# First full version of a pre-layernorm graph-attention layer in direct Bass: normalisation and projection, fp16 hi/lo split, masked aggregation, epilogue

A Trainium2 kernel in raw Bass, reviewed for correctness before it was run.

## The reference

~~~python
import numpy as np
import jax
import jax.numpy as jnp
def _softmax(x, axis=-1):
    return jax.nn.softmax(x, axis=axis)
def _gelu(x):
    return jax.nn.gelu(x, approximate=True)
def _silu(x):
    return jax.nn.silu(x)
def _sigmoid(x):
    return jax.nn.sigmoid(x)
def _layernorm(x, axis=-1, eps=1e-5):
    m = jnp.mean(x, axis=axis, keepdims=True)
    v = jnp.var(x, axis=axis, keepdims=True)
    return (x - m) / jnp.sqrt(v + eps)
def _scatter_add(tgt, idx, src, axis=0):
    return tgt.at[idx].add(src)
def _segment_sum(src, seg, n):
    return jax.ops.segment_sum(src, seg, n)
kernel_name = 'mk_adj_preln_d1_adj_256_28811c'
def setup_inputs(seed: int = 0):
    np.random.seed(seed)
    _w = jnp.asarray
    def _rec_inputs():
        import jax
        import jax.numpy as jnp
        _gk = jax.random.key(seed)
        x = -0.0005207 + 1.001 * jax.random.normal(jax.random.fold_in(_gk, 1), (8192, 256), jnp.float32)
        _w = (1.0 + jnp.arange(8192, dtype=jnp.float32)) ** -0.5
        _w = _w / _w.mean()
        _pij = jnp.clip(0.000488281 * _w[:, None] * _w[None, :], 0.0, 1.0)
        _a = jax.random.uniform(jax.random.fold_in(_gk, 2), (8192, 8192)) < _pij
        adj = _a.astype(jnp.int32)
        return x, adj
    x, adj = _rec_inputs()
    def _L0_gnn_setup():
        import jax, jax.numpy as jnp
        import numpy as np
        N, IN_DIM, OUT_DIM = (8192, 256, 256)
        NEG_INF = -1000000000.0
        key = jax.random.key(seed)
        k1, k2, k3, k4 = jax.random.split(key, 4)
        X = jax.random.normal(k1, (N, IN_DIM), dtype=jnp.float32)
        A = jax.random.randint(k2, (N, N), 0, 2).astype(jnp.int32)
        W_fc = jax.random.normal(k3, (IN_DIM, OUT_DIM), dtype=jnp.float32) * (1.0 / np.sqrt(IN_DIM))
        b_fc = jnp.zeros((OUT_DIM,), dtype=jnp.float32)
        w_att = jax.random.normal(k4, (2 * OUT_DIM,), dtype=jnp.float32) * (1.0 / np.sqrt(2 * OUT_DIM))
        b_att = jnp.zeros((), dtype=jnp.float32)
        return {'X': X, 'A': A, 'W_fc': W_fc, 'b_fc': b_fc, 'w_att': w_att, 'b_att': b_att}
    _L0_gnn_all = _L0_gnn_setup()
    _L0_gnn_in = {k: v for k, v in _L0_gnn_all.items() if k in ('W_fc', 'b_fc', 'w_att', 'b_att', )}
    del _L0_gnn_all
    return {
        "x": x,
        "adj": adj,
        "L0_gnn_W_fc": _L0_gnn_in["W_fc"],
        "L0_gnn_b_fc": _L0_gnn_in["b_fc"],
        "L0_gnn_w_att": _L0_gnn_in["w_att"],
        "L0_gnn_b_att": _L0_gnn_in["b_att"],
    }
def reference(x, adj, L0_gnn_W_fc, L0_gnn_b_fc, L0_gnn_w_att, L0_gnn_b_att):
    import jax
    import jax.numpy as jnp
    def _L0_gnn_ref(X, A, W_fc, b_fc, w_att, b_att):
        import jax, jax.numpy as jnp
        import numpy as np
        N, IN_DIM, OUT_DIM = (8192, 256, 256)
        NEG_INF = -1000000000.0
        H = X @ W_fc + b_fc
        d = H.shape[1]
        s_src = H @ w_att[:d]
        s_dst = H @ w_att[d:]
        scores = s_src[:, None] + s_dst[None, :] + b_att
        scores = jnp.where(A > 0, scores, jnp.float32(NEG_INF))
        alpha = jax.nn.softmax(scores, axis=1)
        return alpha @ H
    h = jnp.maximum(_layernorm(x, axis=-1), 0.0)
    x = x + _L0_gnn_ref(h, adj, L0_gnn_W_fc, L0_gnn_b_fc, L0_gnn_w_att, L0_gnn_b_att)
    return x
_drawn_inputs = setup_inputs
def setup_inputs(seed=0):
    import zlib
    import numpy as np
    out = dict(_drawn_inputs(seed))
    spreads = {'L0_gnn_b_fc': (0.0, 0.1)}
    factors = {}
    for name, (base, spread) in spreads.items():
        noise = np.random.default_rng([zlib.crc32(name.encode()), seed]).standard_normal(out[name].shape)
        drawn = base * np.exp(spread * noise) if base else spread * noise
        out[name] = jnp.asarray(drawn.astype(out[name].dtype))
    for name, factor in factors.items():
        out[name] = (out[name] * factor).astype(out[name].dtype)
    return out
~~~

## The kernel

A first version; none has passed the check yet.

The kernel computes x plus graph attention over relu(layernorm(x)). It drops the source score, which cancels in the row softmax, and replaces the softmax by a masked weighted sum of exp(s_dst - max) divided by its own count column. Weighted rows are scaled under a proven bound and split into two fp16 halves stored over the fp32 rows, so the 8192 x 8192 aggregation runs as fp16 matmuls at near-fp32 accuracy. Five engine programs with hand-placed semaphores pipeline adjacency load, mask, PE transpose, evacuation, matmul and epilogue, and rows without neighbours take the mean of H.

~~~python
from contextlib import ExitStack
import concourse.bass as bass
from concourse import mybir
ALU = mybir.AluOpType
ACT = mybir.ActivationFunctionType
AX = mybir.AxisListType
F32, F16, I32 = mybir.dt.float32, mybir.dt.float16, mybir.dt.int32
P = 128
N = 8192
D = 256
NT = N // P
KH = D // P
LN_EPS = 1e-5
NV = D + 1
NE = D + 2
GT = 4
NG = NT // GT
CW = 2048
CB = CW // P
CPT = N // CW
NC = NT * CPT
PAIR = 2 * CPT
RAW, MSK, ATR = 4, 4, 8
AHEAD = 3
LAG = 2
SPLIT = 4
LO_SCALE = 2048.0
TOP = 32768.0
TINY = 1e-20
RSTD_STEPS = 5
EPI_STEPS = 5
def build(nc, x, adj, w_fc, b_fc, w_att, out):
    with ExitStack() as ctx:
        def sb(name, shape, dt=F32):
            return ctx.enter_context(nc.sbuf_tensor(name, shape, dt))
        def sem(name):
            return ctx.enter_context(nc.semaphore(name))
        h_ext = sb("h_ext", [P, NT, NE])
        raw = sb("raw", [P, RAW, CW], I32)
        mask = sb("mask", [P, MSK, CW], F16)
        at = sb("at", [P, ATR, CW], F16)
        x_in = sb("x_in", [P, 2, GT, D])
        stats = sb("stats", [P, GT, 6])
        mean_var = sb("mean_var", [P, 2, GT, 2])
        std = sb("std", [P, 2, GT])
        rstd = sb("rstd", [P, GT])
        var_eps = sb("var_eps", [P, GT])
        newton = sb("newton", [P, GT])
        y = sb("y", [P, 2, GT, D])
        y_t = sb("y_t", [P, 2, D])
        w_ext = sb("w_ext", [P, KH, NE])
        w_sq = sb("w_sq", [P, KH, D])
        wa_b = sb("wa_b", [P, 2 * D])
        b_ext = sb("b_ext", [P, NE])
        w_prod = sb("w_prod", [P, 2, KH + 1, D])
        ident = sb("ident", [P, P])
        ident16 = sb("ident16", [P, P], F16)
        ones_n = sb("ones_n", [P, P])
        eps = sb("eps", [P, 1])
        h_part = sb("h_part", [P, GT, NE])
        h_sum = sb("h_sum", [P, D])
        h_mean = sb("h_mean", [P, D])
        w_norm_sq = sb("w_norm_sq", [P, 1])
        w_norm = sb("w_norm", [P, 1])
        b_max = sb("b_max", [P, 1])
        h_bound = sb("h_bound", [P, 1])
        inv_bound = sb("inv_bound", [P, 1])
        e_scale = sb("e_scale", [P, 1])
        s_max = sb("s_max", [P, 1])
        m_all = sb("m_all", [P, 1])
        neg_m = sb("neg_m", [P, 1])
        e = sb("e", [P, NT])
        es = sb("es", [P, NT])
        prod = sb("prod", [P, SPLIT, NV])
        rest = sb("rest", [P, SPLIT, NV])
        x_res = sb("x_res", [P, 2, D])
        lo_sum = sb("lo_sum", [P, NV])
        total = sb("total", [P, NV])
        den = sb("den", [P, 1])
        rden = sb("rden", [P, 1])
        lonely = sb("lonely", [P, 1])
        base = sb("base", [P, D])
        y_out = sb("y_out", [P, 2, D])
        tp = ctx.enter_context(nc.psum_tensor("tp", [P, 2, CW], F16))
        acc = ctx.enter_context(nc.psum_tensor("acc", [P, 2, 2, 512], F32))
        parts = h_ext[:].rearrange("p t c -> p (t c)").bitcast(F16).rearrange("p (t h c) -> p t h c", h=2, c=NE)
        weights_in = sem("weights_in")
        x_in_s = [sem(f"x_in_{k}") for k in range(2)]
        raw_in = [sem(f"raw_in_{k}") for k in range(RAW)]
        x_res_in = [sem(f"x_res_in_{k}") for k in range(2)]
        stored = [sem(f"stored_{k}") for k in range(2)]
        ident_ready = sem("ident_ready")
        consts = sem("consts")
        ident16_ready = sem("ident16_ready")
        w_ready = sem("w_ready")
        w_sq_ready = sem("w_sq_ready")
        norms_psum = sem("norms_psum")
        norm_max = sem("norm_max")
        norm_root = sem("norm_root")
        bound_step = sem("bound_step")
        stats_done = sem("stats_done")
        var_ready = sem("var_ready")
        std_ready = sem("std_ready")
        rstd_step = sem("rstd_step")
        y_ready = sem("y_ready")
        yt_psum = sem("yt_psum")
        yt_ready = sem("yt_ready")
        h_psum = sem("h_psum")
        h_ready = sem("h_ready")
        part_sum = sem("part_sum")
        h_sum_ready = sem("h_sum_ready")
        h_mean_psum = sem("h_mean_psum")
        h_mean_ready = sem("h_mean_ready")
        s_max_ready = sem("s_max_ready")
        m_ready = sem("m_ready")
        neg_m_ready = sem("neg_m_ready")
        e_ready = sem("e_ready")
        es_ready = sem("es_ready")
        prod_ready = sem("prod_ready")
        hi_ready = sem("hi_ready")
        rest_ready = sem("rest_ready")
        split_done = sem("split_done")
        masked = sem("masked")
        transposed = sem("transposed")
        evacuated = sem("evacuated")
        summed = sem("summed")
        epi_step = sem("epi_step")
        acc_read = sem("acc_read")
        out_ready = sem("out_ready")
        x_groups = x.rearrange("(g t p) d -> g p t d", t=GT, p=P)
        x_tiles = x.rearrange("(t p) d -> t p d", p=P)
        out_tiles = out.rearrange("(t p) d -> t p d", p=P)
        adj_tiles = adj.rearrange("(t p) c -> t p c", p=P)
        def wait(eng, s, count):
            if not isinstance(count, int) or count > 0:
                eng.wait_ge(s, count)
        block = ctx.enter_context(nc.Block())
        @block.sync
        def _(sp):
            sp.dma_start(w_ext[:, :, 0:D], w_fc.rearrange("(k p) d -> p k d", p=P)).then_inc(weights_in, 16)
            sp.dma_start(wa_b[:], w_att.partition_broadcast(P)).then_inc(weights_in, 16)
            sp.dma_start(b_ext[:, 0:D], b_fc.partition_broadcast(P)).then_inc(weights_in, 16)
            def load_x(w):
                for k in range(2):
                    wait(sp, y_ready, GT * (2 * w + k - 1))
                    sp.dma_start(x_in[:, k], x_groups[2 * w + k]).then_inc(x_in_s[k], 16)
            def load_chunk(u, half, q):
                wait(sp, masked, PAIR * u + CPT * half + q - RAW + 1)
                sp.dma_start(raw[:, q % RAW], adj_tiles[2 * u + half, :, q * CW:(q + 1) * CW]).then_inc(raw_in[q % RAW], 16)
            load_x(0)
            for w in range(1, CPT + 1):
                load_x(w)
                load_chunk(0, 0, w - 1)
            with sp.Fori(CPT + 1, NG // 2) as w:
                load_x(w)
            def store(i, slot):
                wait(sp, out_ready, i + 1)
                sp.dma_start(out_tiles[i], y_out[:, slot]).then_inc(stored[slot], 16)
            def load_residual(i, slot):
                wait(sp, out_ready, i - 1)
                sp.dma_start(x_res[:, slot], x_tiles[i]).then_inc(x_res_in[slot], 16)
            def row_tile(u, half, first=0):
                i = 2 * u + half
                for q in range(first, CPT):
                    load_chunk(u, half, q)
                if not isinstance(i, int) or i >= 3:
                    store(i - 3, 1 - half)
                if not isinstance(i, int) or i >= 1:
                    load_residual(i - 1, 1 - half)
            row_tile(0, 0, first=CPT)
            row_tile(0, 1)
            row_tile(1, 0)
            row_tile(1, 1)
            with sp.Fori(2, NT // 2) as u:
                for half in range(2):
                    row_tile(u, half)
            store(NT - 3, 1)
            load_residual(NT - 1, 1)
            store(NT - 2, 0)
            store(NT - 1, 1)
            for slot in range(2):
                sp.wait_ge(stored[slot], 16 * (NT // 2))
        @block.gpsimd
        def _(pool):
            nc.gpsimd.memset(ident[:], 0.0).then_inc(ident_ready, 1)
            pool.wait_ge(ident_ready, 1)
            nc.gpsimd.affine_select(out=ident[:], in_=ident[:], compare_op=ALU.not_equal, fill=1.0, base=0,
                                    pattern=[[-1, P]], channel_multiplier=1).then_inc(ident_ready, 1)
            pool.wait_ge(h_ready, GT)
            nc.gpsimd.tensor_copy(h_part[:], h_ext[:, 0:GT]).then_inc(part_sum, 1)
            with pool.Fori(1, NG) as g:
                pool.wait_ge(h_ready, GT * (g + 1))
                pool.wait_ge(part_sum, g)
                nc.gpsimd.tensor_tensor(h_part[:], h_part[:], h_ext[:, bass.ds(g * GT, GT)], ALU.add).then_inc(part_sum, 1)
            pool.wait_ge(s_max_ready, 1)
            nc.gpsimd.partition_all_reduce(m_all[:], s_max[:], P, bass.bass_isa.ReduceOp.max).then_inc(m_ready, 1)
        @block.tensor
        def _(pe):
            pe.wait_ge(w_sq_ready, 1)
            pe.wait_ge(consts, 2)
            for k in range(KH):
                mm = nc.tensor.matmul(acc[:, 1, 0, 0:D], ones_n[:], w_sq[:, k], start=(k == 0), stop=(k == KH - 1))
            mm.then_inc(norms_psum, 1)
            pe.wait_ge(norm_max, 1)
            pe.wait_ge(ident_ready, 2)
            pe.wait_ge(w_ready, 1)
            def turn(w, m):
                t = 2 * GT * w + m
                slot = (m // GT) % 2
                pe.wait_ge(y_ready, t + 1)
                wait(pe, yt_ready, t - 1)
                for k in range(KH):
                    mm = nc.tensor.transpose(acc[:, 0, m % 2, k * P:(k + 1) * P], y[:, slot, m % GT, k * P:(k + 1) * P], ident[:])
                mm.then_inc(yt_psum, 1)
            def times_w(g, n):
                t = GT * g + n
                pe.wait_ge(yt_ready, t + 1)
                wait(pe, h_ready, t - 1)
                for k in range(KH):
                    mm = nc.tensor.matmul(acc[:, 1, n % 2, 0:NE], y_t[:, n % 2, k * P:(k + 1) * P], w_ext[:, k],
                                          start=(k == 0), stop=(k == KH - 1))
                mm.then_inc(h_psum, 1)
            def two_groups(w, last=False):
                for m in range(2 * GT):
                    g, n = 2 * w + m // GT, m % GT
                    if not (last and m == 2 * GT - 1):
                        turn(w, m + 1)
                    times_w(g, n)
            turn(0, 0)
            two_groups(0)
            with pe.Fori(1, NG // 2 - 1) as w:
                two_groups(w)
            two_groups(NG // 2 - 1, last=True)
            def transpose_chunk(u, c):
                g = PAIR * u + c
                pe.wait_ge(masked, g + 1)
                wait(pe, evacuated, g - 1)
                for b in range(CB):
                    mm = nc.tensor.transpose(tp[:, c % 2, b * P:(b + 1) * P], mask[:, c % MSK, b * P:(b + 1) * P], ident16[:])
                mm.then_inc(transposed, 1)
            def multiply_chunk(u, c):
                g, q, half = PAIR * u + c, c % CPT, c // CPT
                pe.wait_ge(evacuated, g + 1)
                if isinstance(u, int) and u == 0 and half == 0:
                    pe.wait_ge(split_done, CB * (q + 1))
                if q == 0:
                    wait(pe, acc_read, 2 * u + half - 1)
                for b in range(CB):
                    t = q * CB + b
                    for part in range(2):
                        mm = nc.tensor.matmul(acc[:, half, part, 0:NV], at[:, c % ATR, b * P:(b + 1) * P], parts[:, t, part, 0:NV],
                                              start=(t == 0), stop=(t == NT - 1))
                mm.then_inc(summed, 1)
            pe.wait_ge(ident16_ready, 1)
            for c in range(AHEAD):
                transpose_chunk(0, c)
            pe.wait_ge(h_sum_ready, 1)
            nc.tensor.matmul(acc[:, 0, 0, 0:D], ones_n[:], h_sum[:], start=True, stop=True).then_inc(h_mean_psum, 1)
            pe.wait_ge(h_mean_ready, 1)
            def pair(u, last=False):
                for c in range(PAIR):
                    if not (last and c + AHEAD >= PAIR):
                        transpose_chunk(u, c + AHEAD)
                    multiply_chunk(u, c)
            pair(0)
            with pe.Fori(1, NT // 2 - 1) as u:
                pair(u)
            pair(NT // 2 - 1, last=True)
        @block.scalar
        def _(act):
            act.wait_ge(norm_max, 1)
            nc.scalar.activation(w_norm[:], w_norm_sq[:], ACT.Sqrt, scale=float(D * N)).then_inc(norm_root, 1)
            act.wait_ge(consts, 2)
            def group(w, k):
                g = 2 * w + k
                act.wait_ge(var_ready, GT * (g + 1))
                wait(act, rstd_step, RSTD_STEPS * (g - 1))
                nc.scalar.activation(std[:, k], mean_var[:, k, :, 1], ACT.Sqrt, bias=eps[:, 0:1]).then_inc(std_ready, 1)
                for n in range(GT):
                    t = GT * g + n
                    act.wait_ge(yt_psum, t + 1)
                    wait(act, h_psum, t - 1)
                    nc.scalar.activation(y_t[:, n % 2], acc[:, 0, n % 2, 0:D], ACT.Copy).then_inc(yt_ready, 1)
            for k in range(2):
                group(0, k)
            with act.Fori(1, NG // 2) as w:
                for k in range(2):
                    group(w, k)
            def evacuate(u, c):
                g = PAIR * u + c
                act.wait_ge(transposed, g + 1)
                wait(act, summed, g - ATR + 1)
                nc.scalar.activation(at[:, c % ATR], tp[:, c % 2], ACT.Copy).then_inc(evacuated, 1)
            act.wait_ge(neg_m_ready, 1)
            nc.scalar.activation(e[:], h_ext[:, :, D], ACT.Exp, bias=neg_m[:, 0:1]).then_inc(e_ready, 1)
            for c in range(AHEAD):
                evacuate(0, c)
            def product(w, n):
                t = SPLIT * w + n
                wait(act, rest_ready, t - SPLIT + 1)
                nc.scalar.activation(prod[:, n], h_ext[:, t, 0:NV], ACT.Copy, scale=es[:, bass.ds(t, 1)]).then_inc(prod_ready, 1)
            def low_part(w, n):
                t = SPLIT * w + n
                act.wait_ge(rest_ready, t + 1)
                nc.scalar.activation(parts[:, t, 1, 0:NV], rest[:, n], ACT.Copy, scale=LO_SCALE).then_inc(split_done, 1)
            act.wait_ge(es_ready, 2)
            for n in range(SPLIT):
                product(0, n)
            for q in range(CPT):
                last = q == CPT - 1
                with act.Fori(q * CB // SPLIT, (q + 1) * CB // SPLIT - last) as w:
                    for n in range(SPLIT):
                        low_part(w, n)
                        product(w + 1, n)
                if last:
                    for n in range(SPLIT):
                        low_part(NT // SPLIT - 1, n)
                evacuate(0, AHEAD + q)
            for c in range(AHEAD + CPT, PAIR):
                evacuate(0, c)
            with act.Fori(1, NT // 2) as u:
                for c in range(PAIR):
                    evacuate(u, c)
        @block.vector
        def _(dve):
            nc.vector.memset(ones_n[:], 1.0 / N).then_inc(consts, 1)
            nc.vector.memset(eps[:], LN_EPS).then_inc(consts, 1)
            dve.wait_ge(weights_in, 48)
            nc.vector.tensor_tensor(w_sq[:], w_ext[:, :, 0:D], w_ext[:, :, 0:D], ALU.mult).then_inc(w_sq_ready, 1)
            for j, half in ((0, 1), (1, 0)):
                for r, row in enumerate((w_ext[:, 0], w_ext[:, 1], b_ext[:])):
                    last = nc.vector.tensor_tensor_reduce(out=w_prod[:, j, r], in0=row[:, 0:D], in1=wa_b[:, half * D:(half + 1) * D],
                                                          scale=1.0, scalar=0.0, op0=ALU.mult, op1=ALU.add,
                                                          accum_out=row[:, D + j:D + j + 1])
            last.then_inc(w_ready, 1)
            dve.wait_ge(norms_psum, 1)
            nc.vector.tensor_reduce(w_norm_sq[:], acc[:, 1, 0, 0:D], AX.X, ALU.max).then_inc(norm_max, 1)
            nc.vector.tensor_reduce(b_max[:], b_ext[:, 0:D], AX.X, ALU.max, apply_absolute_value=True).then_inc(bound_step, 1)
            dve.wait_ge(norm_root, 1)
            dve.wait_ge(bound_step, 1)
            nc.vector.tensor_scalar(h_bound[:], w_norm[:], b_max[:, 0:1], TINY, ALU.add, ALU.max).then_inc(bound_step, 1)
            dve.wait_ge(bound_step, 2)
            nc.vector.reciprocal(inv_bound[:], h_bound[:]).then_inc(bound_step, 1)
            dve.wait_ge(bound_step, 3)
            nc.vector.tensor_scalar(e_scale[:], inv_bound[:], TOP, None, ALU.mult).then_inc(bound_step, 1)
            dve.wait_ge(ident_ready, 2)
            nc.vector.tensor_copy(ident16[:], ident[:]).then_inc(ident16_ready, 1)
            def invert_std(g, k):
                wait(dve, h_ready, GT * g)
                dve.wait_ge(std_ready, g + 1)
                nc.vector.reciprocal(rstd[:], std[:, k]).then_inc(rstd_step, 1)
            def normalise(w, k):
                g = 2 * w + k
                dve.wait_ge(x_in_s[k], 16 * (w + 1))
                for n in range(GT):
                    nc.vector.bn_stats(stats[:, n], x_in[:, k, n]).then_inc(stats_done, 1)
                dve.wait_ge(stats_done, GT * (g + 1))
                if not isinstance(g, int) or g > 0:
                    invert_std(g - 1, 1 - k)
                for n in range(GT):
                    nc.vector.bn_aggr(mean_var[:, k, n], stats[:, n]).then_inc(var_ready, 1)
                dve.wait_ge(var_ready, GT * (g + 1))
                wait(dve, yt_psum, GT * (g - 1))
                for n in range(GT):
                    nc.vector.tensor_scalar(y[:, k, n], x_in[:, k, n], mean_var[:, k, n, 0:1], 0.0,
                                            ALU.subtract, ALU.max).then_inc(y_ready, 1)
            def finish(w, k):
                g = 2 * w + k
                dve.wait_ge(rstd_step, RSTD_STEPS * g + 1)
                nc.vector.tensor_scalar(var_eps[:], mean_var[:, k, :, 1], LN_EPS, None, ALU.add).then_inc(rstd_step, 1)
                nc.vector.tensor_tensor(newton[:], rstd[:], rstd[:], ALU.mult).then_inc(rstd_step, 1)
                dve.wait_ge(rstd_step, RSTD_STEPS * g + 3)
                nc.vector.scalar_tensor_tensor(newton[:], newton[:], -0.5, var_eps[:], ALU.mult, ALU.mult).then_inc(rstd_step, 1)
                dve.wait_ge(rstd_step, RSTD_STEPS * g + 4)
                nc.vector.scalar_tensor_tensor(rstd[:], newton[:], 1.5, rstd[:], ALU.add, ALU.mult).then_inc(rstd_step, 1)
                dve.wait_ge(rstd_step, RSTD_STEPS * g + 5)
                for n in range(GT):
                    t = GT * g + n
                    dve.wait_ge(h_psum, t + 1)
                    nc.vector.scalar_tensor_tensor(h_ext[:, t], acc[:, 1, n % 2, 0:NE], rstd[:, n:n + 1], b_ext[:],
                                                   ALU.mult, ALU.add).then_inc(h_ready, 1)
            normalise(0, 0)
            normalise(0, 1)
            finish(0, 0)
            with dve.Fori(1, NG // 2) as w:
                normalise(w, 0)
                finish(w - 1, 1)
                normalise(w, 1)
                finish(w, 0)
            invert_std(NG - 1, 1)
            finish(NG // 2 - 1, 1)
            dve.wait_ge(h_ready, NT)
            nc.vector.tensor_reduce(s_max[:], h_ext[:, :, D], AX.X, ALU.max).then_inc(s_max_ready, 1)
            def make_mask(u, c):
                g = PAIR * u + c
                dve.wait_ge(raw_in[c % RAW], 16 * (PAIR // RAW * u + c // RAW + 1))
                wait(dve, transposed, g - MSK + 1)
                nc.vector.tensor_scalar(mask[:, c % MSK], raw[:, c % RAW], 0.0, None, ALU.is_gt).then_inc(masked, 1)
            make_mask(0, 0)
            dve.wait_ge(part_sum, NG)
            nc.vector.tensor_reduce(h_sum[:], h_part[:, :, 0:D].rearrange("p t d -> p d t"), AX.X, ALU.add).then_inc(h_sum_ready, 1)
            dve.wait_ge(m_ready, 1)
            nc.vector.tensor_scalar(neg_m[:], m_all[:], -1.0, None, ALU.mult).then_inc(neg_m_ready, 1)
            make_mask(0, 1)
            dve.wait_ge(e_ready, 1)
            dve.wait_ge(bound_step, 4)
            nc.vector.tensor_scalar(es[:], e[:], e_scale[:, 0:1], None, ALU.mult).then_inc(es_ready, 1)
            nc.vector.tensor_scalar(h_ext[:, :, D], e[:], 0.0, h_bound[:, 0:1], ALU.mult, ALU.add).then_inc(es_ready, 1)
            make_mask(0, 2)
            make_mask(0, 3)
            dve.wait_ge(h_mean_psum, 1)
            nc.vector.tensor_copy(h_mean[:], acc[:, 0, 0, 0:D]).then_inc(h_mean_ready, 1)
            def high_part(w, n):
                t = SPLIT * w + n
                dve.wait_ge(prod_ready, t + 1)
                nc.vector.tensor_copy(parts[:, t, 0, 0:NV], prod[:, n % SPLIT]).then_inc(hi_ready, 1)
            def leave_rest(w, n):
                t = SPLIT * w + n
                dve.wait_ge(hi_ready, t + 1)
                wait(dve, split_done, t - SPLIT + 1)
                nc.vector.tensor_tensor(rest[:, n], prod[:, n], parts[:, t, 0, 0:NV], ALU.subtract).then_inc(rest_ready, 1)
            def split_four(w, last=False):
                for n in range(SPLIT):
                    if not (last and n == SPLIT - 1):
                        high_part(w, n + 1)
                    leave_rest(w, n)
            high_part(0, 0)
            split_four(0)
            for q in range(CPT):
                last = q == CPT - 1
                with dve.Fori(max(1, q * CB // SPLIT), (q + 1) * CB // SPLIT - last) as w:
                    split_four(w)
                if last:
                    split_four(NT // SPLIT - 1, last=True)
                make_mask(0, CPT + q)
            def epilogue(u, half):
                i = 2 * u + half
                dve.wait_ge(summed, CPT * (i + 1))
                nc.vector.tensor_scalar(lo_sum[:], acc[:, half, 1, 0:NV], 1.0 / LO_SCALE, None, ALU.mult).then_inc(epi_step, 1)
                dve.wait_ge(epi_step, EPI_STEPS * i + 1)
                nc.vector.tensor_tensor(total[:], acc[:, half, 0, 0:NV], lo_sum[:], ALU.add).then_inc(acc_read, 1)
                dve.wait_ge(acc_read, i + 1)
                nc.vector.tensor_scalar(den[:], total[:, D:NV], TINY, inv_bound[:, 0:1], ALU.max, ALU.mult).then_inc(epi_step, 1)
                nc.vector.tensor_scalar(lonely[:], total[:, D:NV], 0.0, None, ALU.is_equal).then_inc(epi_step, 1)
                dve.wait_ge(epi_step, EPI_STEPS * i + 3)
                nc.vector.reciprocal(rden[:], den[:]).then_inc(epi_step, 1)
                dve.wait_ge(x_res_in[half], 16 * (u + 1))
                nc.vector.scalar_tensor_tensor(base[:], h_mean[:], lonely[:, 0:1], x_res[:, half], ALU.mult, ALU.add).then_inc(epi_step, 1)
                dve.wait_ge(epi_step, EPI_STEPS * i + 5)
                wait(dve, stored[half], 16 * u)
                nc.vector.scalar_tensor_tensor(y_out[:, half], total[:, 0:D], rden[:, 0:1], base[:], ALU.mult, ALU.add).then_inc(out_ready, 1)
            def pair(u):
                for half in range(2):
                    for q in range(CPT):
                        make_mask(u, CPT * half + q)
                        if q == 0:
                            epilogue(u - LAG // 2, half)
            pair(1)
            with dve.Fori(2, NT // 2) as u:
                pair(u)
            epilogue(NT // 2 - 1, 0)
            epilogue(NT // 2 - 1, 1)
_INS = ["x", "adj", "L0_gnn_W_fc", "L0_gnn_b_fc", "L0_gnn_w_att"]
def kernel(**inputs):
    import numpy as np
    import concourse.bacc as bacc
    from concourse.bass_utils import run_bass_kernel_spmd
    nc = bacc.Bacc("TRN2", target_bir_lowering=False, num_devices=1)
    arrays, args = {}, []
    for name in _INS:
        a = np.ascontiguousarray(inputs[name])
        arrays[name] = a
        args.append(nc.dram_tensor(name, a.shape, mybir.dt.from_np(a.dtype), kind="ExternalInput").ap())
    args.append(nc.dram_tensor("out", (N, D), F32, kind="ExternalOutput").ap())
    build(nc, *args)
    r = run_bass_kernel_spmd(nc, [arrays], core_ids=[0])
    return r.results[0]["out"]
~~~

## The check

The check is the build for the chip, then a run in the instruction-level simulator with its race detector on. The run must end, and the outputs must be finite and agree with the reference within bounds. The ways it can end:

A. it passes
B. a data race: two accesses to the same memory (SBUF, PSUM or DRAM) that nothing orders, a PSUM bank conflict among them
C. a semaphore race: a wait that different increments can meet, or an increment or clear that is not ordered with a wait and can change what the wait sees
D. deadlock or hang: instructions wait on each other for ever, whether the build finds the cycle, the simulator stops, or the run times out
E. NaN or inf turns up in an output or on the way
F. wrong values: finite, but they differ from the reference by more than the check allows
G. a read of memory that was never written or still holds another tile's data, or an access out of bounds
H. the build refuses the kernel: no space, an operand or instruction that the hardware rules do not allow, or a check of the builder such as low-precision accumulation
I. the chip stops the program with an error

## The review, before the run

**Space.** SBUF adds up to about 203.5 KB per partition: `h_ext` 66,048, `raw` 32,768, `at` 32,768, `mask` 16,384, the rest about 55 KB. The Trainium skill's SBUF page leaves about 208 KiB, so it fits. `tp` and `acc` take four PSUM banks each, exactly eight.

**Phase 1 order.**
- `acc[:, 0, m % 2]` is rewritten after `yt_ready >= t - 1`, and `acc[:, 1, n % 2]` after `h_ready >= t - 1`. Both name tile t-2.
- `y_t` waits `h_psum >= t - 1`. `y` waits `yt_psum >= GT*(g-1)`. `x_in` reloads on `y_ready >= GT*(2w+k-1)`. Each is the exact previous user of the slot.
- `rstd_step` gets five increments per group, and the waits at 5g+1, +3, +4 and +5 match. `invert_std` waits `h_ready >= GT*g`, so `rstd` is not overwritten early.
- Progress: PE needs y of group g+1 before the last `times_w` of group g. DVE runs `normalise` for g+1 before `finish` for g, so there is no cycle.

**Rows reused as fp16 (`parts` over `h_ext`).** One row is 1032 bytes; the halves start at 0 and 516.
- `product` reads row t, then `high_part` waits `prod_ready`, `leave_rest` waits `hi_ready`, and `low_part` waits `rest_ready`.
- Pool's reads end before `part_sum >= NG`, and Exp's read before `e_ready`.
- The column D write precedes `act.wait_ge(es_ready, 2)`.
- `prod` and `rest` slots are guarded by t-3 counts. At w=0, `high_part` of t=4 needs product 4, which needs only `rest_ready >= 1`, so the two engines advance.
- PE waits `split_done >= 16(q+1)` for the first row tile.

**Aggregation rings.**
- `mask` reuse waits `transposed >= g-3`, `tp` waits `evacuated >= g-1`, `at` waits `summed >= g-7`, and `raw` waits `masked >= g-3`. All fit depths 4, 2, 8 and 4.
- The accumulators wait `acc_read >= i-1`.
- The phase change is closed by `h_mean_ready` for `acc[:, 0, 0]`, by the last `yt_ready` for `acc[:, 0, 1]`, and by `h_sum_ready`, which follows `h_ready >= NT`, for `acc[:, 1]`.
- The two open accumulation groups are in different banks. By the Trainium skill's PSUM page a start flag clears only its own bank, so neither disturbs the other. Engines overlapping in PSUM touch different banks.

**Lag and stores.** The epilogue of tile i-2 follows `make_mask` of tile i, chunk 0, and needs `summed >= 4(i-1)`. PE reaches that after transposing chunk 4i-2, already masked. SP stores tile i-3 after the loads of tile i. The store of i-2 is issued before any chunk of i+2 is loaded, so `stored` cannot block in a ring. Each slot gets 32 stores, matching `16 * (NT // 2)`.

**Same-engine dependencies.** The Trainium skill's VectorE page says back-to-back DVE instructions do not make read-after-write safe. `b_ext` columns D and D+1 and `h_mean` are covered through PE by `w_ready` to `h_psum` and `h_mean_ready` to `summed`. `total` is rewritten only after `summed`, whose chain includes a mask issued after the previous `y_out`.

**Semaphores.** Each compute semaphore has one incrementing engine. Ring DMA semaphores have one transfer in flight per slot, and the three weight loads share one wait for the full 48.

**Numerics.** `h_bound` is sqrt(D) times the largest column norm plus max|b|, so products stay within 32768. The residual is at most 16, and 16 x 2048 = 32768 fits fp16. For an isolated row the total is exactly 0, `rden` is about 1.8e21 and finite, 0 times it is 0, and `h_mean` is added. Such rows are common, since degree goes down to about 2. Spread of s_dst is small, so a global maximum does not underflow.

**Initialised reads.** `tp` is fully written by 16 transposes, and column 257 of each half is never read.

**Least trusted.** The `bitcast(F16)` view of `h_ext` indexed by a loop register, together with `tensor_tensor_reduce` and the positional forms of `tensor_reduce` and `partition_all_reduce`. These rest on the builder accepting them.

A 0.66, B 0.07, C 0.03, D 0.05, E 0.02, F 0.05, G 0.02, H 0.09, I 0.01

Forecast: A

## The result

The version passed the check.

## Why

The build accepted the kernel and the simulator run ended with no race reported and outputs within bounds. No run with a line removed is shown, so the slips below are worked from the code and marked "not run".

**Projection, DVE against PE.** PE issues `turn(w, m + 1)` before `times_w(g, n)`. The last product of group g, t = 4g+3, therefore waits, in every group but the last, for `y_ready >= 4g+5`, which only `normalise` of group g+1 can give. DVE runs that `normalise` before `finish` of group g. In the opposite order, `finish` would wait for `h_psum >= 4g+4` while PE waited for a y that comes later in DVE's program: a deadlock (not run).

**Rows reused as fp16.** A row of `h_ext` is 1032 bytes, and the two halves start at bytes 0 and 516. `product` reads row t in fp32. `high_part` overwrites it only after `dve.wait_ge(prod_ready, t + 1)`, and `low_part` only after `rest_ready >= t + 1`, which follows it. A count of t in the first wait would let DVE write over a row that ACT may still be reading (not run).

**Column D.** Exp reads the scores there, then DVE replaces them by `h_bound`. `dve.wait_ge(e_ready, 1)` orders the write after the read, and `act.wait_ge(es_ready, 2)` orders it before the products. Waiting for 1 would cover `es` but not the new column (not run).

**Epilogue lag.** After the mask of chunk 4i, DVE waits for tile i-2, `summed >= 4(i-1)`. PE multiplies that tile's last chunk, 4i-5, after transposing chunk 4i-2, which needs 4i-1 masks. DVE has made 4i+1. With a lag of one tile at the same place, the last chunk would be 4i-1, behind the transpose of 4i+2, which needs 4i+3 masks: a deadlock (not run).

**Accumulators.** Before the first chunk of tile i, PE runs `wait(pe, acc_read, 2 * u + half - 1)`, so tile i-2 has been read from both banks of that half. The high and low groups, open together, lie in different banks.

**Epilogue scratch.** `epi_step` rises by five per tile, and the waits at 5i+1, 5i+3 and 5i+5 match. On the last tile no mask follows the previous `y_out`. There `total` is protected by the wait at 5i+1: its increment comes from `lo_sum`, issued after that `y_out` in VectorE's first-in-first-out queue.

**Stores.** The store of tile i-2 is issued in `row_tile` of i+1, before any chunk of tile i+2. The epilogue of tile i, which waits for `stored`, comes after the first mask of i+2, or for the last two tiles after all masks, so the wait can be met.

**Numbers.** `ones_n` is 1/N and the Sqrt scale is D·N, so `w_norm` is sqrt(D) times the largest column norm. With `b_max` added, it bounds every H value, and products stay within 32768. Column D becomes e·32768, and `rden` is `h_bound` over its sum, so the scaling cancels. An isolated row has total 0, a finite `rden`, and receives `h_mean` through `lonely`. That matches the reference, whose softmax over equal scores is uniform.

**Not settled.** The pass does not show which waits are needed and which have slack. It does not show how close the error came to the bound, or how other inputs behave: one global maximum serves all rows, so a wide spread of scores could push products toward fp16's small range.

## On a chip

A simulator pass leaves open whether the chip's Exp and Sqrt, its fp32 matmuls and its fp16 conversions round closely enough to the simulator, and whether the same order holds at real DMA and engine timing. The code softens one part: a Newton step refines `rstd`, and an error of Sqrt in `h_bound` cancels up to the rounding of its reciprocal, since the sums are scaled and unscaled from that same value. No chip run is shown, so this rests on the code alone.

## The review in hindsight

The forecast was right. The deciding step was to place waiter and holder in each engine's program: `normalise` of g+1 before `finish` of g, and the epilogue of i-2 against "transposing chunk 4i-2, already masked". Those counts closed the likeliest hangs, and the exact previous user of each slot closed the slot-reuse races.

One argument does not cover every trip. The review says that `total` is rewritten only after `summed`, "whose chain includes a mask issued after the previous `y_out`". With AHEAD at 3 that holds through tile 62. For tile 63 the two last epilogues run back to back after all 256 masks, so no mask lies between them. The code is still ordered there, by `dve.wait_ge(epi_step, EPI_STEPS * i + 1)`, which also serves every other tile. The conclusion stood; the reason failed at the tail.

The residual bound of 16 is loose: below 32768 half an fp16 step is at most 8. This is harmless. The place given least trust, the `bitcast(F16)` view and the positional operand forms, was left to the builder, and the successful build, with outputs within bounds, settled it for the simulator.

## What to carry to other kernels

In a pipeline with lookahead, write down how far the producer runs ahead and how far the consumer lags, and check that the wait at the lag needs only work already issued. Here, with the epilogue placed after a tile's first mask, three chunks ahead need a lag of two tiles by the counts. Check the drained tail separately: an ordering that comes from lookahead can disappear on the last trip, and then a direct wait or an explicit drain must take over. Where a buffer is reused in another dtype, name the last reader of each old byte range and the semaphore count that proves it has finished.
